# A change to a kernel

A Trainium2 kernel in Tile. Each change is traced through the code before it is run; then its result is given, and at the end why.

## The inputs

From the reference program:

~~~python
kernel_name = 'mk_xattn_seq_d4_seqx_r8_71b4a1'
~~~

The reference program's inputs, by name, type and shape:

~~~text
x: float32 [8, 256, 128]
ctx_512: float32 [8, 64, 64]
mask_BxSxS_ik0: int32 [8, 256, 256]
mask_Bx1xS2_if1: int32 [8, 1, 64]
L0_xattn_Wq: float32 [128, 128]
L0_xattn_Wk: float32 [128, 64]
L0_xattn_Wv: float32 [128, 64]
L0_xattn_Wo: float32 [128, 128]
L0_xattn_gate_w1: float32 [64, 192]
L0_xattn_gate_b1: float32 [64]
L0_xattn_gate_w2: float32 [1, 64]
L0_xattn_gate_b2: float32 [1]
L0_xattn_ent_w: float32 [1, 128]
L0_xattn_ent_b: float32 [1]
L0_xattn_ln_scale: float32 [128]
L0_xattn_ln_bias: float32 [128]
L0_xattn_mem_pos_embed: float32 [1, 64, 128]
L1_xattn_Wq: float32 [128, 128]
L1_xattn_bq: float32 [128]
L1_xattn_Wk: float32 [64, 128]
L1_xattn_bk: float32 [128]
L1_xattn_Wv: float32 [64, 128]
L1_xattn_bv: float32 [128]
L1_xattn_Wo: float32 [128, 128]
L1_xattn_bo: float32 [128]
L2_xattn_norm_g: float32 [128]
L2_xattn_norm_b: float32 [128]
L2_xattn_sa_kv: float32 [6, 128, 2048]
L2_xattn_sa_q: float32 [6, 128, 1024]
L2_xattn_sa_ow: float32 [6, 1024, 128]
L2_xattn_sa_ob: float32 [6, 128]
L2_xattn_ca_kv: float32 [6, 64, 2048]
L2_xattn_ca_q: float32 [6, 128, 1024]
L2_xattn_ca_ow: float32 [6, 1024, 128]
L2_xattn_ca_ob: float32 [6, 128]
L2_xattn_ff_w1: float32 [6, 128, 512]
L2_xattn_ff_b1: float32 [6, 512]
L2_xattn_ff_w2: float32 [6, 512, 128]
L2_xattn_ff_b2: float32 [6, 128]
L2_xattn_pre_g: float32 [6, 128]
L2_xattn_pre_b: float32 [6, 128]
L3_xattn_Wq: float32 [128, 128]
L3_xattn_bq: float32 [128]
L3_xattn_Wk: float32 [64, 128]
L3_xattn_bk: float32 [128]
L3_xattn_Wv: float32 [64, 128]
L3_xattn_bv: float32 [128]
L3_xattn_gamma: float32 [128]
L3_xattn_beta: float32 [128]
~~~

## The kernel

This version passes the check below. Parts that the changes do not touch are left out, as marked.

~~~python
from contextlib import ExitStack
import concourse.bass as bass
import concourse.tile as tile
from concourse import mybir
from concourse.masks import make_identity
from concourse._compat import with_exitstack
F32 = mybir.dt.float32
I32 = mybir.dt.int32
BF16 = mybir.dt.bfloat16
AF = mybir.ActivationFunctionType
ALU = mybir.AluOpType
AX = mybir.AxisListType
PSUM = bass.MemoryType.PSUM
P = 128
B, S, D = 8, 256, 128
M, DM = 64, 64
NL, H, HD, FF = 6, 16, 64, 512
HC = H * HD // P
NT = B * S // P
QT = S // P
BIG = 1.0e30
@with_exitstack
def tile_xattn_stack(ctx: ExitStack, tc: tile.TileContext, io, out: bass.AP):
    nc = tc.nc
    const = ctx.enter_context(tc.tile_pool(name="const", bufs=1))
    wpool = ctx.enter_context(tc.tile_pool(name="wpool", bufs=1))
    act = ctx.enter_context(tc.tile_pool(name="act", bufs=2))
    small = ctx.enter_context(tc.tile_pool(name="small", bufs=4))
    heap = ctx.enter_context(tc.tile_pool(name="heap", bufs=1))
    psum = ctx.enter_context(tc.tile_pool(name="psum", bufs=4, space=PSUM))
    counter = [0]
    def uniq(base):
        counter[0] += 1
        return f"{base}_{counter[0]}"
    def two_banks(base):
        return psum.tile([P, 1024], F32, tag="ps", name=uniq(base))
    def one_bank(base):
        return two_banks(base)[:, :512]
    def tp_tile():
        return one_bank("tp")
    def mm_tile():
        return one_bank("mm")
    def big(tag, bufs=4, shape=(P, 1024), dtype=F32):
        return heap.tile(list(shape), dtype, tag=tag, name=uniq(tag), bufs=bufs)
    def sb(shape, tag, bufs=2, pool=None):
        return (pool or act).tile(shape, F32, tag=tag, name=uniq(tag), bufs=bufs)
    def sm(shape, tag):
        return small.tile(shape, F32, tag=tag, name=uniq(tag))
    def load_const(name, shape):
        t_ = const.tile(shape, F32, tag=name, name=name)
        nc.sync.dma_start(out=t_, in_=io[name])
        return t_
    def bcast_rows(name, parts=P):
        v = io[name]
        t_ = const.tile([parts, v.shape[0]], F32, tag=name, name=name)
        nc.sync.dma_start(out=t_, in_=v.partition_broadcast(parts))
        return t_
    def column(name):
        v = io[name]
        t_ = const.tile([v.shape[0], 1], F32, tag=name, name=name)
        nc.sync.dma_start(out=t_, in_=v.unsqueeze(1))
        return t_
    room = {
        "first": [sb([P, 4096], "eTc", 2, heap), 0],
# ... lines 65 to 68 left out
    def place(where, n, rows=P):
        whole, used = room[where]
        room[where][1] = used + n
        assert used + n <= whole.shape[-1]
        return whole[:rows, used : used + n]
    def load_into(where, name, rows, n, queue=None):
        t_ = place(where, n, rows)
        (queue or nc.sync).dma_start(out=t_, in_=io[name])
        return t_
    def bcast_into(where, name):
        t_ = place(where, D)
        nc.sync.dma_start(out=t_, in_=io[name].partition_broadcast(P))
        return t_
    ident = const.tile([P, P], F32, tag="ident", name="ident")
    make_identity(nc, ident)
    t = const.tile([P, NT, D], F32, tag="t", name="t")
    x_v = io["x"].rearrange("b (j p) d -> p (b j) d", p=P)
    ctx2 = const.tile([P, B, M], F32, tag="ctx2", name="ctx2")
# ... lines 87 to 105 left out
    mask_in = []
    for i, tag in enumerate("kkqq"):
        mask_in.append(big(tag, shape=(P, 2, QT, S), dtype=I32))
        nc.sync.dma_start(out=mask_in[i], in_=mask_v[:, 2 * i : 2 * i + 2])
    ln0_g = column("L0_ln_scale")
# ... lines 111 to 120 left out
    norm_b = column("L2_norm_b")
    pre_g = load_const("L2_pre_gT", [D, NL])
    pre_b = load_const("L2_pre_bT", [D, NL])
    ff_b1 = load_const("L2_ff_b1T", [P, NL, FF // P])
    w3q = load_const("L3_Wq", [D, D])
    w3k = load_const("L3_Wk", [DM, D])
# ... lines 127 to 132 left out
    mhalf = const.tile([P, QT], F32, tag="mhalf", name="mhalf")
    nc.gpsimd.memset(mhalf, -0.5)
    ones = const.tile([B, P], F32, tag="ones", name="ones")
    nc.gpsimd.memset(ones, 1.0)
    tiny = const.tile([B, 1], F32, tag="tiny", name="tiny")
    nc.gpsimd.memset(tiny, 1e-9)
    hmask = const.tile([P, H], F32, tag="hmask", name="hmask")
    nc.gpsimd.memset(hmask, 1.0)
    nc.gpsimd.affine_select(
        out=hmask, in_=hmask, compare_op=ALU.is_ge, fill=0.0, base=0,
        pattern=[[-8, H]], channel_multiplier=1,
    )
    nc.gpsimd.affine_select(
        out=hmask, in_=hmask, compare_op=ALU.is_ge, fill=0.0, base=7,
        pattern=[[8, H]], channel_multiplier=-1,
    )
    hmask8 = const.tile([P, 8], F32, tag="hmask8", name="hmask8")
    for r in range(2):
        rows = slice(64 * r, 64 * r + 64)
        nc.vector.tensor_copy(hmask8[rows], hmask[rows, 8 * r : 8 * r + 8])
    cmask = const.tile([P, 4], F32, tag="cmask", name="cmask")
    nc.gpsimd.memset(cmask, 1.0)
    nc.gpsimd.affine_select(
        out=cmask, in_=cmask, compare_op=ALU.is_ge, fill=0.0, base=0,
        pattern=[[-32, 4]], channel_multiplier=1,
    )
    nc.gpsimd.affine_select(
        out=cmask, in_=cmask, compare_op=ALU.is_ge, fill=0.0, base=31,
        pattern=[[32, 4]], channel_multiplier=-1,
    )
    W = {}
    def load_sa(l):
        sk = sb([D, H * HD], "w_sk", 1, wpool)
        nc.sync.dma_start(out=sk, in_=io["L2_sa_kv"][l][:, : H * HD])
        sv = sb([D, 4, 2, 2 * HD], "w_sv", 1, wpool)
        sv_v = io["L2_sa_kv"][l][:, H * HD :].rearrange("p (g a x) -> p a g x", g=2, a=4)
        for a in range(4):
            nc.sync.dma_start(out=sv[:, a], in_=sv_v[:, a])
        sq = sb([D, H * HD], "w_sq", 1, wpool)
        nc.sync.dma_start(out=sq, in_=io["L2_sa_q"][l])
        sow = sb([P, HC, D], "w_sow", 1, wpool)
        nc.sync.dma_start(out=sow, in_=io["L2_sa_ow"][l].rearrange("(c p) d -> p c d", p=P))
        ob = sb([P, D], "w_sob", 1, wpool)
        nc.sync.dma_start(out=ob, in_=io["L2_sa_ob"][l].partition_broadcast(P))
        W["sa", l] = (sk, sv, sq, sow, ob)
    def load_ca(l):
        ckv = sb([P, H * HD], "w_ckv", 1, wpool)
        for i in range(2):
            nc.sync.dma_start(
                out=ckv[DM * i : DM * i + DM],
                in_=io["L2_ca_kv"][l][:, H * HD * i : H * HD * (i + 1)],
            )
        cq = sb([D, H * HD], "w_cq", 1, wpool)
        nc.sync.dma_start(out=cq, in_=io["L2_ca_q"][l])
        cow = sb([P, HC, D], "w_cow", 1, wpool)
        nc.sync.dma_start(out=cow, in_=io["L2_ca_ow"][l].rearrange("(c p) d -> p c d", p=P))
        ob = sb([P, D], "w_cob", 1, wpool)
        nc.sync.dma_start(out=ob, in_=io["L2_ca_ob"][l].partition_broadcast(P))
        W["ca", l] = (ckv, cq, cow, ob)
    def load_ff(l):
        w1 = sb([D, FF], "w_f1", 1, wpool)
        nc.sync.dma_start(out=w1, in_=io["L2_ff_w1"][l])
        w2 = sb([P, FF // P, D], "w_f2", 1, wpool)
        nc.sync.dma_start(out=w2, in_=io["L2_ff_w2"][l].rearrange("(c p) d -> p c d", p=P))
        ob = sb([P, D], "w_fb", 1, wpool)
        nc.sync.dma_start(out=ob, in_=io["L2_ff_b2"][l].partition_broadcast(P))
        W["ff", l] = (w1, w2, ob)
    dram = ctx.enter_context(tc.tile_pool(name="dram", bufs=1, space=bass.MemoryType.DRAM))
    mask_d = dram.tile([B, S, S], BF16, tag="mask_d", name="mask_d")
    mask_dv = mask_d.rearrange("b (x q) k -> b q x k", q=32)
    def load_mask(b):
        nm = act.tile([P, S // 32, S], BF16, tag="nm", name=uniq("nm"), bufs=2)
        for a in range(4):
            nc.sync.dma_start(out=nm[32 * a : 32 * a + 32], in_=mask_dv[b])
        return nm
    nm2 = const.tile([P, B, M], BF16, tag="nm2", name="nm2")
    nc.vector.memset(nm2, 0.0)
    ones0 = const.tile([P, 32], BF16, tag="ones0", name="ones0")
    nc.vector.memset(ones0, 0.0)
    nc.vector.memset(ones0[0:1], 1.0)
    def stats(xin, eps):
        st = sm([P, QT, 6], "st")
        mv = sm([P, QT, 2], "mv")
        for j in range(QT):
            nc.vector.bn_stats(st[:, j, :], xin[:, j, :])
            nc.vector.bn_aggr(mv[:, j, :], st[:, j, :])
        ve = sm([P, QT], "ve")
        nc.gpsimd.tensor_scalar(ve, mv[:, :, 1], eps, None, ALU.add)
        rstd = sm([P, QT], "rstd")
        nc.gpsimd.tensor_tensor(rstd, ve, mhalf, ALU.pow)
        return mv, rstd
    def tt(b):
        return t[:, QT * b : QT * (b + 1), :]
    plan = {}
    def at(tick, phase, fn):
        plan.setdefault(tick, []).append((phase, fn))
    def copy_to(out_, in_, on_vector=False):
        if on_vector:
            nc.vector.tensor_copy(out_, in_)
        else:
            nc.scalar.copy(out_, in_)
    def residual(b, bias):
        tb = sb([P, QT, D], "tb", 3)
        nc.gpsimd.tensor_tensor(
            tb, tt(b), bias.unsqueeze(1).to_broadcast([P, QT, D]), ALU.add
        )
        return tb
    def values_of(b, wvo):
        ps = two_banks("mm").rearrange("p (r k x) -> p r k x", r=2, k=2)
# ... lines 242 to 251 left out
        vw = big("v", shape=(P, 2, 2, 2, D))
        nc.scalar.copy(
            vw.rearrange("p r k g d -> p (r k g d)"), ps.rearrange("p r k x -> p (r k x)")
        )
        return vw
    def plan_weights_64(tick, qt, qT, keys, values, mask, take):
        tl = {}
        def scores():
            sc = two_banks("sc").rearrange("p (q x) -> p q x", q=4)
            if mask is None:
                for i in range(4):
                    for a in range(4):
# ... lines 264 to 273 left out
                        )
                tl["sc"] = sc.rearrange("p q x -> p (q x)")
                return
            for q in range(4):
# ... lines 278 to 285 left out
                for a in range(4):
# ... lines 287 to 289 left out
                    )
            tl["sc"] = sc.rearrange("p q x -> p (q x)")
        def lower():
            sc = tl.pop("sc")
            e = big("e", shape=(P, 16, M))
            nc.scalar.copy(e.rearrange("p h k -> p (h k)"), sc)
            m = sm([P, 16], "m16")
            nc.vector.tensor_reduce(m, sc.rearrange("p (h k) -> p h k", k=M), AX.X, ALU.max)
            nc.gpsimd.tensor_tensor(
                e, e, m.unsqueeze(2).to_broadcast([P, 16, M]), ALU.subtract
            )
            tl["e"] = e
        def exps():
            nc.scalar.activation(tl["e"], tl["e"], AF.Exp)
        def divide():
            r = sm([P, 16], "r16")
            nc.vector.tensor_reduce(r, tl["e"], AX.X, ALU.add)
            nc.vector.reciprocal(r, r)
            nc.gpsimd.tensor_tensor(
                tl["e"], tl["e"], r.unsqueeze(2).to_broadcast([P, 16, M]), ALU.mult
            )
        def turn():
            e = tl.pop("e").rearrange("p (q h) (k x) -> p (h k) q x", q=4, x=32)
            eT = big("k" if mask is None else "o", shape=(P, 8, 4, 32))
            for i in range(2):
                nc.vector.transpose(eT[:, 4 * i : 4 * i + 4], e[:, 4 * i : 4 * i + 4])
            tl["eT"] = eT
        def sums_by_head():
            ps = mm_tile()
            eT, vw = tl.pop("eT"), values()
            for k in range(2):
                for j in range(4):
                    nc.tensor.matmul(
                        ps[32 * j : 32 * j + 32, :P], lhsT=vw[:, 4 * k + j, :],
                        rhs=eT[:, 2 * j + k].rearrange("p q x -> p (q x)"),
                        start=(k == 0), stop=(k == 1),
                    )
            tl["oT"] = sb([P, P], "o0", 3)
            nc.scalar.copy(tl["oT"], ps[:, :P])
        def outputs():
            ps = mm_tile()
            nc.tensor.matmul(
                ps[:, :D], lhsT=tl.pop("oT"), rhs=S0["wo"], start=True, stop=True
            )
            take(ps)
        def sums():
            ps = mm_tile()
            eT, vw = tl.pop("eT"), values()
            for s in range(8):
                g, r, k = s // 4, s // 2 % 2, s % 2
                nc.tensor.matmul(
                    ps[:, :D], lhsT=eT[:, s].rearrange("p q x -> p (q x)"),
                    rhs=vw[:, r, k, g, :], start=(s == 0), stop=(s == 7),
                )
            take(ps)
        at(tick, 1, scores)
        at(tick, 2, lower)
        at(tick + 1, 2.4, divide)
        at(tick + 2, 2.5, turn)
        if mask is None:
            at(tick + 1, 2.05, exps)
            at(tick + 3, 3.0, sums_by_head)
            at(tick + 3, 4.6, outputs)
        else:
            at(tick, 8, exps)
            at(tick + 3, 3.0, sums)
    S0 = {}
    def keys(w, out_, bias=None):
        ps = mm_tile()
        nc.tensor.matmul(
            ps, lhsT=w, rhs=ctx_all.rearrange("p b m -> p (b m)"), start=True, stop=True
        )
        if bias is None:
            nc.vector.tensor_tensor(
                out_, ps.rearrange("p (b m) -> p b m", b=B),
                posT.unsqueeze(1).to_broadcast([D, B, M]), ALU.add,
            )
        else:
            nc.vector.tensor_scalar(
                out_, ps.rearrange("p (b m) -> p b m", b=B), bias, None, ALU.add
            )
    def small_keys(where, w, bias=None):
        out_ = place(where, B * M).rearrange("p (b m) -> p b m", b=B)
        keys(w, out_, bias)
        return out_
    xT = place("first", B * S)
    gate = const.tile([P, NT], F32, tag="gate", name="gate")
    flag = const.tile([P, B], F32, tag="flag", name="flag")
    nflag = const.tile([P, B], F32, tag="nflag", name="nflag")
    cg = const.tile([64, B], F32, tag="cg", name="cg")
    def turn_x(c):
        ps = tp_tile()
        for j in range(4):
            nc.tensor.transpose(ps[:, j * P : (j + 1) * P], t[:, 4 * c + j, :], ident)
        copy_to(xT[:, c * 512 : (c + 1) * 512], ps, c % 2 == 0)
    def keys_l0():
        S0["k0T"] = small_keys("second", w0k)
    def logits():
        esel = place("second", B * B).rearrange("p (a b) -> p a b", a=B)
        nc.vector.memset(esel, 0.0)
        for b in range(B):
            nc.vector.tensor_copy(esel[:, b, b : b + 1], entw)
        lg_ps = mm_tile()
        for b in range(B):
            nc.tensor.matmul(
                lg_ps[:B, :S], lhsT=esel[:, b, :], rhs=xT[:, b * S : (b + 1) * S],
                start=(b == 0), stop=(b == B - 1),
            )
        S0["lg"] = [big("e")]
        lg, aw, law = (S0["lg"][0][:B, i * S : (i + 1) * S] for i in range(3))
        nc.vector.tensor_scalar(lg, lg_ps[:B, :S], entb, None, ALU.add)
        lmax = sm([B, 1], "lmax")
        nc.vector.tensor_reduce(lmax, lg, AX.X, ALU.max, negate=True)
        lsum = sm([B, 1], "lsum")
        nc.scalar.activation(aw, lg, AF.Exp, bias=lmax, accum_out=lsum)
        nc.vector.reciprocal(lsum, lsum)
        nc.vector.tensor_scalar(aw, aw, lsum, None, ALU.mult)
        S0["lg"] += [aw, law]
    def entropy():
        _, aw, law = S0.pop("lg")
        nc.scalar.activation(law, aw, AF.Ln, bias=tiny)
        nc.vector.tensor_mul(law, law, aw)
        nent = sm([B, 1], "lmax")
        nc.vector.tensor_reduce(nent, law, AX.X, ALU.add)
        read = sm([B, 1], "read")
        nc.vector.tensor_scalar(read, nent, -1.0, None, ALU.is_lt)
        S0["rdiag"] = sm([B, B], "rdiag")
        nc.vector.tensor_scalar(S0["rdiag"], ident[:B, :B], read, None, ALU.mult)
    def pool_context():
        S0["pooled"] = sm([DM, B], "pooled")
        nc.vector.tensor_reduce(S0["pooled"], ctx_all, AX.X, ALU.add)
        nc.vector.tensor_scalar(S0["pooled"], S0["pooled"], 1.0 / M, None, ALU.mult)
    def gate_context():
        cg_ps = mm_tile()
        nc.tensor.matmul(cg_ps[:64, :B], lhsT=w1b, rhs=S0["pooled"], start=True, stop=True)
        nc.vector.tensor_scalar(cg, cg_ps[:64, :B], b1g, None, ALU.add)
    def gate_inputs():
        S0["h"] = []
        for half in range(2):
            ps = two_banks("mm")
            for i in range(2):
                c = 2 * half + i
                nc.tensor.matmul(
                    ps[:64, i * 512 : (i + 1) * 512], lhsT=w1a,
                    rhs=xT[:, c * 512 : (c + 1) * 512], start=True, stop=True,
                )
            S0["h"].append(ps)
    def gate_hidden():
        S0["hs"] = [big("k"), big("k")]
        for b in range(B):
            h = S0["hs"][b // 4][:64, (b % 4) * S : (b % 4 + 1) * S]
            ps = S0["h"][b // 4][:64, (b % 4) * S : (b % 4 + 1) * S]
            nc.scalar.activation(h, ps, AF.Sigmoid, bias=cg[:, b : b + 1])
            nc.vector.scalar_tensor_tensor(h, ps, cg[:, b : b + 1], h, ALU.add, ALU.mult)
    def gates():
        ps = mm_tile()
        for n in range(NT):
            nc.tensor.matmul(
                ps[:, n : n + 1], lhsT=S0["hs"][n // 8][:64, (n % 8) * P : (n % 8 + 1) * P],
                rhs=w2g, start=True, stop=True,
            )
        nc.scalar.activation(gate, ps[:, :NT], AF.Sigmoid, bias=b2g)
    def flags():
        ps = mm_tile()
        nc.tensor.matmul(ps[:, :B], lhsT=ones, rhs=S0["rdiag"], start=True, stop=True)
        nc.vector.tensor_copy(flag, ps[:, :B])
        nc.vector.tensor_scalar(nflag, flag, -1.0, 1.0, ALU.mult, ALU.add)
    def turn_outputs():
        perm = place("first", P)
        nc.gpsimd.tensor_copy(
            perm.rearrange("p (j a f) -> p j a f", j=4, a=4),
            ident.rearrange("p (a j f) -> p j a f", j=4, a=4),
        )
        ps = mm_tile()
        nc.tensor.matmul(ps[:, :D], lhsT=perm, rhs=w0o, start=True, stop=True)
        S0["wo"] = place("first", D)
        nc.vector.tensor_copy(S0["wo"], ps[:, :D])
    def fold_l1():
        scale = float(D) ** -0.5
        k1T = S0["k1T"] = small_keys("third", w1k, b1k)
        tps = tp_tile()
        nc.tensor.transpose(tps[:, :P], w1q, ident)
        wqT = place("second", P)
        nc.scalar.mul(wqT, tps[:, :P], scale)
        S0["wqT"] = wqT
    def fold_l1_keys():
        scale = float(D) ** -0.5
        k1T, wqT = S0["k1T"], S0["wqT"]
        ps = mm_tile()
        nc.tensor.matmul(
            ps, lhsT=wqT, rhs=k1T.rearrange("p b m -> p (b m)"), start=True, stop=True
        )
        S0["K1q"] = place("third", B * M).rearrange("p (b m) -> p b m", b=B)
        nc.scalar.copy(S0["K1q"].rearrange("p b m -> p (b m)"), ps)
        S0["bqb"] = place("fourth", P)
        nc.vector.tensor_scalar(S0["bqb"], b1q.to_broadcast([P, P]), scale, None, ALU.mult)
    def fold_l1_values():
        tps = tp_tile()
        nc.tensor.transpose(tps[:, :DM], w1v, ident[:DM, :DM])
        wvT = place("second", DM)
        nc.scalar.copy(wvT, tps[:, :DM])
        bvb = place("second", P)
        nc.vector.tensor_copy(bvb, b1v.to_broadcast([P, P]))
        S0["wvT"], S0["bvb"] = wvT, bvb
    def fold_l1_outputs():
        wvT, bvb = S0["wvT"], S0["bvb"]
        ps = two_banks("mm")
        nc.tensor.matmul(ps[:DM, :D], lhsT=wvT, rhs=w1o, start=True, stop=True)
        nc.tensor.matmul(ps[:, 512 : 512 + D], lhsT=bvb, rhs=w1o, start=True, stop=True)
        wvo = place("second", D)
        bvo = place("second", D)
        nc.scalar.copy(wvo[:DM], ps[:DM, :D])
        nc.scalar.copy(bvo, ps[:, 512 : 512 + D])
        S0["wvo1"], S0["bvo"] = wvo, bvo
    def values_l1():
        ps = two_banks("mm")
        for j in range(QT):
            for b in range(B):
# ... lines 508 to 510 left out
                )
        S0["VW1"] = sb([P, B, D], "AT", 1, heap)
        nc.vector.tensor_tensor(
            S0["VW1"], ps.rearrange("p (b d) -> p b d", b=B),
            S0["bvo"].unsqueeze(1).to_broadcast([P, B, D]), ALU.add,
        )
    def mask_keys():
        mi = big("q", dtype=I32)
        mi = mi[0:1, : B * M].rearrange("p (b m) -> p b m", b=B)
        nc.sync.dma_start(out=mi, in_=io["mask_Bx1xS2_if1"].rearrange("b o m -> o b m"))
        nc.vector.tensor_scalar(nm2[0:1], mi, 0.0, -BIG, ALU.is_equal, ALU.mult)
    mask_bf = []
    def mask(i):
        if i % 2 == 0:
            mask_bf.append(big("v", shape=(P, 4, QT, S), dtype=BF16))
        nc.vector.tensor_scalar(
            mask_bf[i // 2][:, 2 * (i % 2) : 2 * (i % 2) + 2], mask_in[i], 0.0, -BIG,
            ALU.is_equal, ALU.mult,
        )
    def store_masks():
        for i in range(2):
            nc.sync.dma_start(
                out=mask_d[4 * i : 4 * i + 4].rearrange("b (h p) k -> p b h k", p=P),
                in_=mask_bf[i],
            )
    def plan_start():
        at(-4, 0, lambda: turn_x(0))
        at(-4, 1, keys_l0)
        at(-4, 2, pool_context)
        for c in range(1, 4):
            at(0, 3.1 + 0.1 * c, lambda c=c: turn_x(c))
        at(0, 3.6, gate_context)
        at(1, 3.0, gate_inputs)
        at(1, 3.1, gate_hidden)
        at(1, 3.2, turn_outputs)
        for i in range(4):
            at(1, 8.5, lambda i=i: mask(i))
        at(1, 8.6, store_masks)
        at(2, 3.4, gates)
        at(2, 3.6, logits)
        at(3, 4, entropy)
        at(3, 4.1, fold_l1)
        at(4, 4, flags)
        at(4, 4.1, fold_l1_keys)
        at(5, 4, fold_l1_values)
        at(6, 4, fold_l1_outputs)
        at(7, 4, values_l1)
        at(16, 6, mask_keys)
    def plan_l0(b, T):
        st = {}
        def queries():
            ps = mm_tile()
            nc.tensor.matmul(
                ps[:, :S], lhsT=w0q, rhs=xT[:, b * S : (b + 1) * S], start=True, stop=True
            )
            st["q"] = sb([P, QT, D], "xn", 3).rearrange("p a d -> p (a d)")
            nc.scalar.mul(st["q"], ps[:, :S], 8.0 ** -0.5)
        def spread_keys():
            st["k"] = big("q", shape=(D, 8, M))
            nc.gpsimd.tensor_tensor(
                st["k"], S0["k0T"][:, b].unsqueeze(1).to_broadcast([D, 8, M]),
                hmask8.unsqueeze(2).to_broadcast([D, 8, M]), ALU.mult,
            )
        def make_values():
            ps = mm_tile()[:, : 2 * 32].rearrange("p (k x) -> p k x", k=2)
            for k in range(2):
                for a in range(4):
# ... lines 578 to 581 left out
                    )
            st["VW"] = big("v")[:, :256].rearrange("p (s x) -> p s x", x=32)
            nc.vector.tensor_tensor(
                st["VW"].rearrange("p s (a f) -> p s a f", a=4),
                ps.rearrange("p k (j f) -> p (k j) f", j=4).unsqueeze(2).to_broadcast(
                    [P, 8, 4, 8]
                ),
                cmask.unsqueeze(1).unsqueeze(3).to_broadcast([P, 8, 4, 8]), ALU.mult,
            )
        def add(qt, ps):
            if qt == 0:
                st["y"] = sb([P, QT, D], "y")
            n = QT * b + qt
            nc.vector.scalar_tensor_tensor(
                st["y"][:, qt, :], ps[:, :D], gate[:, n : n + 1], t[:, n, :], ALU.mult, ALU.add
            )
        def moments():
            mv, rstd = stats(st["y"], 1e-5)
            nm = sm([P, QT], "nm")
            nc.gpsimd.tensor_tensor(nm, mv[:, :, 0], rstd, ALU.mult)
            st["nm"], st["rstd"] = sm([P, QT], "nm0"), rstd
            nc.gpsimd.tensor_scalar(st["nm"], nm, -1.0, None, ALU.mult)
        def normal():
            y = st["y"]
            for j in range(QT):
                nc.scalar.activation(
                    y[:, j, :], y[:, j, :], AF.Identity, scale=st["rstd"][:, j : j + 1],
                    bias=st["nm"][:, j : j + 1],
                )
            st["kept"] = sb([P, QT, D], "tb", 3)
            nc.scalar.mul(st["kept"], tt(b), nflag[:, b : b + 1])
        def scaled():
            ps = tp_tile()
            y = st.pop("y")
            for j in range(QT):
                nc.tensor.transpose(ps[:, j * P : (j + 1) * P], y[:, j, :], ident)
            st["yT"] = sb([D, S], "tT", 5)
            nc.scalar.activation(st["yT"], ps[:, :S], AF.Identity, scale=ln0_g, bias=ln0_b)
        def mix():
            ps = tp_tile()
            yT = st.pop("yT")
            for j in range(QT):
                nc.tensor.transpose(
                    ps[:, j * P : (j + 1) * P], yT[:, j * P : (j + 1) * P], ident
                )
            nc.vector.scalar_tensor_tensor(
                tt(b), ps[:, :S].rearrange("p (a d) -> p a d", a=QT), flag[:, b : b + 1],
                st.pop("kept"), ALU.mult, ALU.add,
            )
        at(T - 2, 3.3, queries)
        at(T - 2, 7, spread_keys)
        at(T + 2, 3.2, make_values)
        for qt in range(QT):
            plan_weights_64(
                T + qt, qt, lambda: st["q"], lambda: st["k"], lambda: st["VW"], None,
                lambda ps, qt=qt: add(qt, ps),
            )
        at(T + 4, 6, moments)
        at(T + 5, 2.95, normal)
        at(T + 5, 4.8, scaled)
        at(T + 6, 4.7, mix)
    def plan_l1(b, T):
        st = {}
        def trans():
            ps = tp_tile()
            for j in range(QT):
                nc.tensor.transpose(ps[:, j * P : (j + 1) * P], tt(b)[:, j, :], ident)
            st["tT"] = sb([D, S], "tT", 5)
            nc.scalar.copy(st["tT"], ps[:, :S])
            st["tb"] = residual(b, b1o)
        def weights():
            sc = mm_tile()
            for j in range(QT):
                nc.tensor.matmul(
                    sc[:, j * M : (j + 1) * M], lhsT=st["tT"][:, j * P : (j + 1) * P],
                    rhs=S0["K1q"][:, b, :], start=True, stop=False,
                )
                nc.tensor.matmul(
                    sc[:, j * M : (j + 1) * M], lhsT=S0["bqb"], rhs=S0["k1T"][:, b, :],
                    start=False, stop=True,
                )
            nm = sm([P, QT], "nm1")
            nc.vector.tensor_reduce(
                nm, sc[:, :P].rearrange("p (j k) -> p j k", j=QT), AX.X, ALU.max, negate=True
            )
            st["e"] = sb([P, P], "e1")
            st["r"] = sm([P, QT], "r1")
            for j in range(QT):
                nc.scalar.activation(
                    st["e"][:, j * M : (j + 1) * M], sc[:, j * M : (j + 1) * M], AF.Exp,
                    bias=nm[:, j : j + 1], accum_out=st["r"][:, j : j + 1],
                )
        def turn():
            nc.vector.reciprocal(st["r"], st["r"])
            tps = tp_tile()
            nc.tensor.transpose(tps[:, :P], st.pop("e"), ident)
            st["eT"] = sb([P, P], "o0", 3)
            nc.scalar.copy(st["eT"], tps[:, :P])
        def values():
            ps = two_banks("mm").rearrange("p (j x) -> p j x", j=QT)
            eT = st.pop("eT")
            for j in range(QT):
                rows = slice(j * M, (j + 1) * M)
                nc.tensor.matmul(
                    ps[:, j, :D], lhsT=eT[rows, :], rhs=S0["VW1"][rows, b, :],
                    start=True, stop=True,
                )
            for j in range(QT):
                nc.vector.scalar_tensor_tensor(
                    t[:, QT * b + j, :], ps[:, j, :D], st["r"][:, j : j + 1], st["tb"][:, j, :],
                    ALU.mult, ALU.add,
                )
        for n, step in enumerate((trans, weights, turn, values)):
            at(T + n, 4.5 - 0.1 * n, step)
    def ahead(b, stats_at, normal_at, tT_at, g, bias, st, on_scalar=True):
        def moments():
            st["mv"] = sm([P, QT, 2], "mv")
            for j in range(QT):
                six = sm([P, 6], "six")
                nc.vector.bn_stats(six, tt(b)[:, j, :])
                nc.vector.bn_aggr(st["mv"][:, j, :], six)
        def scales():
            mv = st["mv"]
            ve = sm([P, QT], "ve")
            nc.gpsimd.tensor_scalar(ve, mv[:, :, 1], 1e-5, None, ALU.add)
            st["rstd"] = sm([P, QT], "rstd")
            nc.gpsimd.tensor_tensor(st["rstd"], ve, mhalf, ALU.pow)
            if on_scalar:
                nm = sm([P, QT], "nm")
                nc.gpsimd.tensor_tensor(nm, mv[:, :, 0], st["rstd"], ALU.mult)
                st["nm"] = sm([P, QT], "nm2")
                nc.gpsimd.tensor_scalar(st["nm"], nm, -1.0, None, ALU.mult)
        def normal():
            st["xn"] = sb([P, QT, D], "xn", 3)
            for j in range(QT):
                if on_scalar:
                    nc.scalar.activation(
                        st["xn"][:, j, :], tt(b)[:, j, :], AF.Identity,
                        scale=st["rstd"][:, j : j + 1], bias=st["nm"][:, j : j + 1],
                    )
                else:
                    nc.vector.tensor_scalar(
                        st["xn"][:, j, :], tt(b)[:, j, :], st["mv"][:, j, 0:1],
                        st["rstd"][:, j : j + 1], ALU.subtract, ALU.mult,
                    )
        def trans():
            ps = tp_tile()
            xn = st.pop("xn")
            for j in range(QT):
                nc.tensor.transpose(ps[:, j * P : (j + 1) * P], xn[:, j, :], ident)
            st["tT"] = sb([D, S], "tT", 5)
            nc.scalar.activation(st["tT"], ps[:, :S], AF.Identity, scale=g, bias=bias)
        at(*stats_at, moments)
        at(stats_at[0], 8.4, scales)
        at(*normal_at, normal)
        at(*tT_at, trans)
    def plan_sa(l, b, T):
        st = {"q": [], "k": [], "v": [], "oT": [], "eT": []}
        def project(w, tag, scale, c4, on_vector):
            res = big(tag, shape=(P, HC // 2, S))
            ps = two_banks("mm")
# ... lines 743 to 754 left out
        def project_v(half_):
# ... lines 756 to 767 left out
            st["v"].append(res)
        def plan_weights(tick, second, g, jj):
            tl = {}
            def scores():
# ... lines 772 to 783 left out
            def exps():
# ... lines 785 to 798 left out
                tl["e"], tl["rs"] = e, rs
            def divide():
                e, rs = tl["e"], tl["rs"]
                nc.vector.reciprocal(rs, rs)
                for i in range(4):
                    nc.gpsimd.tensor_scalar(
                        e[:, i, :], e[:, i, :], rs[:, i : i + 1], 1.0, ALU.mult, ALU.mult
                    )
            def turn():
                e = tl.pop("e")
                if len(st["eT"]) <= g:
                    st["eT"].append(sb([P, 2, 8, 8, 32], "eTc", 2, heap))
                eT = st["eT"][g]
                for r in range(2):
                    nc.vector.transpose(
                        eT[:, r, :, 2 * jj : 2 * jj + 2, :],
                        e[:, 2 * r : 2 * r + 2, :].rearrange("p j (k x) -> p k j x", x=32),
                    )
# ... lines 817 to 819 left out
            at(tick + second, 2.2 if second else 8.1, turn)
        def values(g):
            ops = [two_banks("mm").rearrange("p (a x) -> p a x", a=2) for _ in range(2)]
            for kb in range(8):
                for a in range(4):
                    for r in range(2):
                        rows = slice(32 * a, 32 * a + 32)
                        nc.tensor.matmul(
                            ops[a // 2][r * HD : (r + 1) * HD, a % 2, :S],
                            lhsT=st["v"][kb // 4][
                                rows, kb % 4, (2 * g + r) * HD : (2 * g + r + 1) * HD
                            ],
                            rhs=st["eT"][g][rows, r, kb].rearrange("p a x -> p (a x)"),
                            start=(kb == 0), stop=(kb == 7),
                        )
            oT = big("o", shape=(P, HC // 2, S))
            st["oT"].append(oT)
            for i in range(2):
                copy_to(oT[:, 2 * i : 2 * i + 2, :], ops[i][:, :, :S], i == 0)
        def out_proj():
            sow = W["sa", l][3]
            st["ps"] = mm_tile()
            for j in range(QT):
                for c in range(HC):
                    nc.tensor.matmul(
                        st["ps"][:, j * D : (j + 1) * D],
                        lhsT=st["oT"][c // 4][:, c % 4, j * P : (j + 1) * P],
                        rhs=sow[:, c, :], start=(c == 0), stop=(c == HC - 1),
                    )
        def add_out():
            nc.vector.tensor_add(
                tt(b), st.pop("ps")[:, :S].rearrange("p (a d) -> p a d", a=QT), st["tb"]
            )
        def res():
            st["tb"] = residual(b, W["sa", l][4])
        def mask():
            st["nm"] = load_mask(b)
# ... lines 857 to 872 left out
    def plan_ca_weights(l, T):
        st = {}
        W["fold", l] = st
        def turned(i):
            w = W["ca", l][i]
            z = big("o", shape=(P, 4, HC, 32))
            nc.vector.transpose(z, w.rearrange("p (c j x) -> p j c x", j=4, x=32))
            zd = dram.tile([4, 32, 4, HC * 32], F32, tag="wd", name=uniq("wd"), bufs=2)
            for j in range(4):
                nc.sync.dma_start(
                    out=zd[j].rearrange("b i x -> i b x"),
                    in_=z[:, j].rearrange("p c x -> p (c x)"),
                )
            W["cab", l, i] = zd
        def fetched(i):
            w = W["ca", l][i]
            nc.sync.dma_start(out=w, in_=W.pop(("cab", l, i)).rearrange("j b i x -> (j b) (i x)"))
            st[i] = w.rearrange("p (i c x) -> p i c x", i=4, x=32)
        def regrouped():
            st["kvT"] = big("o", shape=(P, HC, 4, 32))
            nc.gpsimd.tensor_copy(st["kvT"].rearrange("p c i x -> p i c x"), st[0])
        def folded(name, part, w, scale=None):
            def fn():
                tiles = [two_banks("mm").rearrange("p (c d) -> p c d", c=HC) for _ in range(2)]
                res = sb([P, HC, D], name, 1, heap)
                for c in range(HC):
                    for r in range(2):
# ... lines 900 to 907 left out
                for r in range(2):
                    rows = slice(r * HD, (r + 1) * HD)
                    if scale is None:
                        nc.scalar.copy(res[rows], tiles[r][rows])
                    else:
                        nc.scalar.mul(res[rows], tiles[r][rows], scale)
                st[name] = res
# ... lines 915 to 918 left out
        at(T + 1, 8.05, regrouped)
        at(T + 2, 3.6, folded("AT", 0, lambda c: st[1][:, :, c, :], HD ** -0.5))
        at(T + 3, 3.6, folded("WVO", 1, lambda c: W["ca", l][2][:, c, :]))
    keys_of = {}
    def plan_ca(l, b, T):
        st = {}
        fold = W["fold", l]
        def keys_both():
            res = [big("q", shape=(D, 4, 4, M)) for _ in range(2)]
            for g in range(2):
                ps = two_banks("mm").rearrange("p (r a x) -> p r a x", r=2, a=4)
                for a in range(4):
                    for r in range(2):
                        rows = slice(r * DM, (r + 1) * DM)
                        nc.tensor.matmul(
                            ps[:, r, a, :], lhsT=fold["AT"][rows, 4 * g + a, :],
                            rhs=ctx2[rows, b : b + 2, :].rearrange("p b m -> p (b m)"),
                            start=True, stop=True,
                        )
                for i in range(2):
                    nc.scalar.copy(
                        res[i][:, :, 2 * g : 2 * g + 2, :].rearrange("p a r k -> p r a k"),
                        ps[:, :, :, i * M : (i + 1) * M],
                    )
            keys_of[b], keys_of[b + 1] = res
        def make_values():
            st["VW"] = values_of(b, fold["WVO"])
        def res():
            st["tb"] = residual(b, W["ca", l][3])
        ahead(b, (T - 4, 6), (T - 3, 2.95), (T - 2, 2.9), norm_g, norm_b, st)
        if b % 2 == 0:
            at(T - 2, 3.7, keys_both)
        at(T + 2, 3.2, make_values)
        at(T + 2, 7, res)
        def add(qt, ps):
            nc.vector.tensor_add(t[:, QT * b + qt, :], ps[:, :D], st["tb"][:, qt, :])
        for qt in range(QT):
            plan_weights_64(
                T + qt, qt, lambda: st["tT"], lambda: keys_of[b], lambda: st["VW"],
                nm2[:, b].unsqueeze(1).to_broadcast([P, 4, M]), lambda ps, qt=qt: add(qt, ps),
            )
    def plan_ff(l, b, T, T_second):
        st = {}
        def first():
            w1 = W["ff", l][0]
            hT = big("o", shape=(P, FF // P, S))
            ps = two_banks("mm")
            for c in range(FF // P):
                nc.tensor.matmul(
                    ps[:, c * S : (c + 1) * S], lhsT=w1[:, c * P : (c + 1) * P], rhs=st["tT"],
                    start=True, stop=True,
                )
            for c in range(FF // P):
                nc.scalar.activation(
                    hT[:, c, :], ps[:, c * S : (c + 1) * S], AF.Relu, bias=ff_b1[:, l, c : c + 1]
                )
            st["hT"] = hT
            st["tb"] = residual(b, W["ff", l][2])
        def second():
            w2 = W["ff", l][1]
            ps = mm_tile()
            hT = st.pop("hT")
            for j in range(QT):
                for c in range(FF // P):
                    nc.tensor.matmul(
                        ps[:, j * D : (j + 1) * D], lhsT=hT[:, c, j * P : (j + 1) * P],
                        rhs=w2[:, c, :], start=(c == 0), stop=(c == FF // P - 1),
                    )
            nc.vector.tensor_add(
                tt(b), ps[:, :S].rearrange("p (a d) -> p a d", a=QT), st["tb"]
            )
        ahead(b, (T - 3, 6), (T - 2, 3.3), (T - 1, 2.9), pre_g[:, l : l + 1], pre_b[:, l : l + 1], st)
        at(T, 3.1, first)
        at(T_second, 3.2, second)
    out_v = out.rearrange("b (j p) d -> b p j d", p=P)
    def plan_l3(b, T):
        st = {}
        def trans():
            ps = tp_tile()
            for j in range(QT):
                nc.tensor.transpose(ps[:, j * P : (j + 1) * P], tt(b)[:, j, :], ident)
            st["tT"] = sb([D, S], "tT", 5)
            nc.scalar.copy(st["tT"], ps[:, :S])
        def project():
            ps = mm_tile()
            nc.tensor.matmul(ps[:, :S], lhsT=w3q, rhs=st.pop("tT"), start=True, stop=True)
            nc.tensor.matmul(
                ps[:M, S : S + D], lhsT=ctx2[:DM, b], rhs=w3v, start=True, stop=True
            )
            st["q"] = sb([D, S], "q1")
            nc.vector.tensor_scalar(
                st["q"], ps[:, :S], b3q, float(D) ** -0.5, ALU.add, ALU.mult
            )
            st["v"] = sb([M, D], "v1")
            nc.vector.tensor_add(st["v"], ps[:M, S : S + D], b3v)
        def weights():
            sc = mm_tile()
            nc.tensor.matmul(sc[:M, :S], lhsT=S0["k3T"][:, b], rhs=st.pop("q"), start=True, stop=True)
            nm = sm([M, 1], "nm3")
            nc.vector.tensor_reduce(nm, sc[:M, :S], AX.X, ALU.max, negate=True)
            st["e"] = sb([M, S], "tT", 5)
            st["rs"] = sm([M, 1], "rs3")
            nc.scalar.activation(st["e"], sc[:M, :S], AF.Exp, bias=nm, accum_out=st["rs"])
        def values():
            v, rs = st.pop("v"), st.pop("rs")
            nc.vector.reciprocal(rs, rs)
            nc.vector.tensor_scalar(v, v, rs, None, ALU.mult)
            ps = mm_tile()
            for j in range(QT):
                nc.tensor.matmul(
                    ps[:, j * D : (j + 1) * D], lhsT=st["e"][:, j * P : (j + 1) * P], rhs=v,
                    start=True, stop=True,
                )
            y = st["y"] = sb([P, QT, D], "y")
            nc.vector.tensor_add(y, ps[:, :S].rearrange("p (a d) -> p a d", a=QT), tt(b))
            st["norm"] = stats(y, 1e-6)
        def finish():
            y, (mv, rstd) = st.pop("y"), st.pop("norm")
            for j in range(QT):
                nc.vector.tensor_scalar(
                    y[:, j, :], y[:, j, :], mv[:, j, 0:1], rstd[:, j : j + 1],
                    ALU.subtract, ALU.mult,
                )
            nc.gpsimd.tensor_tensor(y, y, ln3_g.unsqueeze(1).to_broadcast([P, QT, D]), ALU.mult)
            nc.gpsimd.tensor_tensor(y, y, ln3_b.unsqueeze(1).to_broadcast([P, QT, D]), ALU.add)
            nc.sync.dma_start(out=out_v[b], in_=y)
        for n, step in enumerate((trans, project, weights, values, finish)):
            at(T + n, 4.5 - 0.1 * n, step)
    at(0, -1, lambda: load_sa(0))
    at(8, -1, lambda: load_ca(0))
    at(8, -0.9, lambda: load_ff(0))
    plan_start()
    for b in range(B):
        plan_l0(b, 2 * b)
        plan_l1(b, 2 * b + 7)
    T0 = 2 * B + 1
    for l in range(NL):
        T_ca = T0 + 4 * B
        T_next = T_ca + 2 * B
        for b in range(B):
            plan_sa(l, b, T0 + 4 * b)
        plan_ca_weights(l, T_ca - 6)
        for b in range(B):
            plan_ca(l, b, T_ca + 2 * b)
            T_ff = T_ca + 2 * b + 7
            plan_ff(l, b, T_ff, T_ff + (2 if l + 1 < NL else 1))
        if l > 0:
            at(T0 + 8, -1, lambda l=l: load_ff(l))
        if l + 1 < NL:
            at(T_ca + 4, -1, lambda l=l: load_sa(l + 1))
            at(T_next + 1, -1, lambda l=l: load_ca(l + 1))
        T0 = T_next
    def keys_l3():
        S0["k3T"] = sb([D, B, M], "AT", 1, heap)
        keys(w3k, S0["k3T"], b3k)
    at(T_ca + 11, 3.9, keys_l3)
    for b in range(B):
        plan_l3(b, T_ca + 2 * b + 9)
    engines = (
        mybir.EngineType.PE, mybir.EngineType.DVE, mybir.EngineType.Activation,
        mybir.EngineType.Pool,
    )
    order = mybir.DependencyInfo(mybir.DependencyClass.NoSync, mybir.DependencyReason.DATA)
    last = {}
    for tick in sorted(plan):
        for _, fn in sorted(plan[tick], key=lambda item: item[0]):
            traced = nc.cur_bb.bb.instructions
            start = len(traced)
            fn()
            for ins in nc.cur_bb.bb.instructions[start:]:
                if ins.engine not in engines:
                    continue
                if ins.engine in last:
                    tc.add_manual_dep(ins, last[ins.engine].name, order, reason="plan")
                last[ins.engine] = ins
def _layout(x):
    import numpy as np
    def T(a):
        return np.ascontiguousarray(np.asarray(a).T)
    a = {
# ... lines 1099 to 1112 left out
        "L2_pre_bT": T(x["L2_xattn_pre_b"]),
        "L2_ff_b1T": np.transpose(np.reshape(x["L2_xattn_ff_b1"], (NL, FF // P, P)), (2, 0, 1)),
    }
    for name in ("gate_b1", "gate_b2", "ent_b", "ln_scale", "ln_bias"):
# ... lines 1117 to 1125 left out
def kernel(**inputs):
    import concourse.bacc as _bacc
    import concourse.tile as _tile
    from concourse import mybir as _mybir
    from concourse.bass_utils import run_bass_kernel_spmd as _run
    nc = _bacc.Bacc("TRN2", target_bir_lowering=False, num_devices=1)
    arrays, io = {}, {}
    for name, a in _layout(inputs).items():
        arrays[f"in_{name}_dram"] = a
        io[name] = nc.dram_tensor(
            f"in_{name}_dram", a.shape, _mybir.dt.from_np(a.dtype), kind="ExternalInput"
        ).ap()
    out = nc.dram_tensor("out_0_dram", (B, S, D), F32, kind="ExternalOutput").ap()
# ... lines 1139 to 1143 left out
~~~

## The check

Each version is built for the chip and then run in the instruction-level simulator with its race detector on. The run must end, and the outputs must be finite and agree with the reference within bounds. A version can fail by a data race, a semaphore race, a deadlock, NaN or inf, wrong values, a read of memory that it has not written, or a refusal by the build. The simulator fills memory that was never written with NaN and refuses most reads of bytes that still belong to an earlier tile. Tile gives a tile its slot at its first write; tiles of one tag take their slots in the order in which the code first writes them, while other ready work may be reordered; a deadlock over slots is found when the kernel is built.

## Change 1, to the kernel above

~~~diff
--- before.py
+++ after.py
@@ -160,6 +160,8 @@
         out=cmask, in_=cmask, compare_op=ALU.is_ge, fill=0.0, base=31,
         pattern=[[32, 4]], channel_multiplier=-1,
     )
+    cones = const.tile([P, 4, 8], F32, tag="cones", name="cones")
+    nc.gpsimd.tensor_copy(cones, cmask.unsqueeze(2).to_broadcast([P, 4, 8]))
     W = {}
     def load_sa(l):
         sk = sb([D, H * HD], "w_sk", 1, wpool)
@@ -315,17 +317,22 @@
                 nc.vector.transpose(eT[:, 4 * i : 4 * i + 4], e[:, 4 * i : 4 * i + 4])
             tl["eT"] = eT
         def sums_by_head():
-            ps = mm_tile()
+            ps = two_banks("mm").rearrange("p (i x) -> p i x", i=2)
             eT, vw = tl.pop("eT"), values()
-            for k in range(2):
-                for j in range(4):
-                    nc.tensor.matmul(
-                        ps[32 * j : 32 * j + 32, :P], lhsT=vw[:, 4 * k + j, :],
-                        rhs=eT[:, 2 * j + k].rearrange("p q x -> p (q x)"),
-                        start=(k == 0), stop=(k == 1),
-                    )
+            for i in range(2):
+                for k in range(2):
+                    for j in range(4):
+                        nc.tensor.matmul(
+                            ps[32 * j : 32 * j + 32, i, :P],
+                            lhsT=cones.rearrange("p a f -> p (a f)") if i == 0
+                            else vw[:, 4 * k + j, :],
+                            rhs=eT[:, 2 * j + k].rearrange("p q x -> p (q x)"),
+                            start=(k == 0), stop=(k == 1),
+                        )
+            r = sb([P, P], "r0", 2)
+            nc.vector.reciprocal(r, ps[:, 0, :P])
             tl["oT"] = sb([P, P], "o0", 3)
-            nc.scalar.copy(tl["oT"], ps[:, :P])
+            nc.vector.tensor_tensor(tl["oT"], ps[:, 1, :P], r, ALU.mult)
         def outputs():
             ps = mm_tile()
             nc.tensor.matmul(
@@ -344,14 +351,15 @@
             take(ps)
         at(tick, 1, scores)
         at(tick, 2, lower)
-        at(tick + 1, 2.4, divide)
-        at(tick + 2, 2.5, turn)
         if mask is None:
             at(tick + 1, 2.05, exps)
-            at(tick + 3, 3.0, sums_by_head)
-            at(tick + 3, 4.6, outputs)
+            at(tick + 1, 2.5, turn)
+            at(tick + 2, 3.0, sums_by_head)
+            at(tick + 2, 4.6, outputs)
         else:
             at(tick, 8, exps)
+            at(tick + 1, 2.4, divide)
+            at(tick + 2, 2.5, turn)
             at(tick + 3, 3.0, sums)
     S0 = {}
     def keys(w, out_, bias=None):
@@ -555,7 +563,7 @@
         at(5, 4, fold_l1_values)
         at(6, 4, fold_l1_outputs)
         at(7, 4, values_l1)
-        at(16, 6, mask_keys)
+        at(15, 6, mask_keys)
     def plan_l0(b, T):
         st = {}
         def queries():
@@ -630,16 +638,16 @@
             )
         at(T - 2, 3.3, queries)
         at(T - 2, 7, spread_keys)
-        at(T + 2, 3.2, make_values)
+        at(T + 1, 3.2, make_values)
         for qt in range(QT):
             plan_weights_64(
                 T + qt, qt, lambda: st["q"], lambda: st["k"], lambda: st["VW"], None,
                 lambda ps, qt=qt: add(qt, ps),
             )
-        at(T + 4, 6, moments)
-        at(T + 5, 2.95, normal)
-        at(T + 5, 4.8, scaled)
-        at(T + 6, 4.7, mix)
+        at(T + 3, 6, moments)
+        at(T + 4, 2.95, normal)
+        at(T + 4, 4.8, scaled)
+        at(T + 5, 4.7, mix)
     def plan_l1(b, T):
         st = {}
         def trans():
@@ -957,7 +965,7 @@
                 T + qt, qt, lambda: st["tT"], lambda: keys_of[b], lambda: st["VW"],
                 nm2[:, b].unsqueeze(1).to_broadcast([P, 4, M]), lambda ps, qt=qt: add(qt, ps),
             )
-    def plan_ff(l, b, T, T_second):
+    def plan_ff(l, b, T, T_second, steps=None):
         st = {}
         def first():
             w1 = W["ff", l][0]
@@ -987,8 +995,9 @@
             nc.vector.tensor_add(
                 tt(b), ps[:, :S].rearrange("p (a d) -> p a d", a=QT), st["tb"]
             )
-        ahead(b, (T - 3, 6), (T - 2, 3.3), (T - 1, 2.9), pre_g[:, l : l + 1], pre_b[:, l : l + 1], st)
-        at(T, 3.1, first)
+        first_at, *steps = steps or (3.1, (T - 3, 6), (T - 2, 3.3), (T - 1, 2.9))
+        ahead(b, *steps, pre_g[:, l : l + 1], pre_b[:, l : l + 1], st)
+        at(T, first_at, first)
         at(T_second, 3.2, second)
     out_v = out.rearrange("b (j p) d -> b p j d", p=P)
     def plan_l3(b, T):
@@ -1019,10 +1028,12 @@
             st["e"] = sb([M, S], "tT", 5)
             st["rs"] = sm([M, 1], "rs3")
             nc.scalar.activation(st["e"], sc[:M, :S], AF.Exp, bias=nm, accum_out=st["rs"])
+        def divide():
+            rs = st.pop("rs")
+            nc.vector.reciprocal(rs, rs)
+            nc.vector.tensor_scalar(st["v"], st["v"], rs, None, ALU.mult)
         def values():
-            v, rs = st.pop("v"), st.pop("rs")
-            nc.vector.reciprocal(rs, rs)
-            nc.vector.tensor_scalar(v, v, rs, None, ALU.mult)
+            v = st.pop("v")
             ps = mm_tile()
             for j in range(QT):
                 nc.tensor.matmul(
@@ -1042,16 +1053,21 @@
             nc.gpsimd.tensor_tensor(y, y, ln3_g.unsqueeze(1).to_broadcast([P, QT, D]), ALU.mult)
             nc.gpsimd.tensor_tensor(y, y, ln3_b.unsqueeze(1).to_broadcast([P, QT, D]), ALU.add)
             nc.sync.dma_start(out=out_v[b], in_=y)
-        for n, step in enumerate((trans, project, weights, values, finish)):
-            at(T + n, 4.5 - 0.1 * n, step)
+        at(T, 0.5, trans)
+        at(T, 4.5, project)
+        at(T + 1, 4.3, weights)
+        at(T + 1, 8.6, divide)
+        at(T + 2, 4.2, values)
+        at(T + 3, 4.1, finish)
     at(0, -1, lambda: load_sa(0))
     at(8, -1, lambda: load_ca(0))
     at(8, -0.9, lambda: load_ff(0))
     plan_start()
     for b in range(B):
         plan_l0(b, 2 * b)
-        plan_l1(b, 2 * b + 7)
-    T0 = 2 * B + 1
+        plan_l1(b, 2 * b + 6)
+    T0 = 2 * B
+    T_end = {}
     for l in range(NL):
         T_ca = T0 + 4 * B
         T_next = T_ca + 2 * B
@@ -1061,7 +1077,18 @@
         for b in range(B):
             plan_ca(l, b, T_ca + 2 * b)
             T_ff = T_ca + 2 * b + 7
-            plan_ff(l, b, T_ff, T_ff + (2 if l + 1 < NL else 1))
+            if l + 1 < NL:
+                plan_ff(l, b, T_ff, T_ff + 2)
+            elif b < B - 2:
+                plan_ff(l, b, T_ff, T_ff + 1)
+            else:
+                T_ff -= b - B + 3
+                done = T_ca + 2 * b + 4
+                plan_ff(
+                    l, b, T_ff, T_ff + 1,
+                    (4.6, (done, 6), (done, 8.7), (T_ff, 2.9)),
+                )
+            T_end[b] = T_ff + 1
         if l > 0:
             at(T0 + 8, -1, lambda l=l: load_ff(l))
         if l + 1 < NL:
@@ -1069,11 +1096,11 @@
             at(T_next + 1, -1, lambda l=l: load_ca(l + 1))
         T0 = T_next
     def keys_l3():
-        S0["k3T"] = sb([D, B, M], "AT", 1, heap)
+        S0["k3T"] = big("k", shape=(D, B, 2 * M))[:, :, :M]
         keys(w3k, S0["k3T"], b3k)
-    at(T_ca + 11, 3.9, keys_l3)
+    at(T_ca + 6, 3.9, keys_l3)
     for b in range(B):
-        plan_l3(b, T_ca + 2 * b + 9)
+        plan_l3(b, T_end[b] + 1)
     engines = (
         mybir.EngineType.PE, mybir.EngineType.DVE, mybir.EngineType.Activation,
         mybir.EngineType.Pool,
~~~

### Trace

1. The diff, hunk by hunk.
 - `cones`: new const tile [128, 4, 8] F32, 128 B per partition, filled by GpSimd from `cmask`.
 - `sums_by_head`: one two-bank "ps" tile, a denominator pass in bank half 0 and a value pass in half 1; new tag "r0"; the evacuation moves to VectorE.
 - `plan_weights_64`: without a mask, `divide` is gone and `turn`, `sums_by_head` and `outputs` come one tick earlier.
 - `mask_keys`: tick 16 to 15.
 - `plan_l0`: `make_values`, `moments`, `normal`, `scaled` and `mix` all one tick earlier.
 - `plan_ff`: an optional `steps` argument.
 - `plan_l3`: `divide` split out of `values`; new ticks.
 - Driver: `plan_l1` at 2b+6, `T0 = 2 * B`, `T_end`, later FF placement for the last two batches.
 - `k3T`: tag "AT" to tag "k", at `T_ca + 6`; `plan_l3` at `T_end[b] + 1`.

2. `cones`. `cmask` is finished by its second `affine_select` before the copy is traced, so Tile has the producer. Input and output are in SBUF, legal for GpSimd. Flattened, column 8a+f holds 1 on partitions 32a to 32a+31. Closed.

3. Does the denominator match the numerator? `VW` is laid out [P, 8, (a f)] and multiplied by `cmask` over a, so for row 32j+8a+f the value pass takes the 32 partitions of block a, from `eT[:, 2 * j + k]` with k = 0, 1. The ones pass uses the same columns with the same a, so row 32j+8a+f of half 0 is the sum over 2 x 32 = 64 keys of that head. `lower` still subtracts the per-head maximum, so a sum is at least 1 and the reciprocal is finite. Closed.

4. PSUM in `sums_by_head`. For i=0 the outputs start at bank 0, for i=1 at column 512, the other 2 KiB bank. For i=0, k=0, j=0..3 each `start` matmul covers quadrant j only; k=1 then accumulates there. The Trainium skill's PSUM page says `first_mm` clears the bank on the quadrants written, so groups in different quadrants are independent. `reciprocal` reads one PSUM tensor; `tensor_tensor` reads one from PSUM and `r` from SBUF, within the one-PSUM-input limit. Tile orders both reads behind the matmuls. Closed.

5. The shifted weights, b=0, T=0, qt=0: `scores` (0,1), `lower` (0,2), `exps` (1,2.05), `turn` (1,2.5), `make_values` (1,3.2), `sums_by_head` (2,3.0), `outputs` (2,4.6). For qt=1 all of these but `make_values` come one tick later, ending at (3,4.6). `st["VW"]` exists before (2,3.0). `add` reads `gate`, written by `gates` at (2,3.4), before (2,4.6). `moments` at (3,6) follows qt=1's add at (3,4.6). Closed. The `scores` and `make_values` bodies are partly left out, which does not affect these ticks.

6. Which start-up products do the earlier `plan_l0` steps read? `normal` contains `nc.scalar.mul(st["kept"], tt(b), nflag[:, b : b + 1])`, and `mix` reads `flag[:, b : b + 1]`. Both tiles come from `const.tile` with no fill at creation. Their only printed writers are in `flags`: `nc.vector.tensor_copy(flag, ps[:, :B])` and `nc.vector.tensor_scalar(nflag, flag, -1.0, 1.0, ...)`.
 `flags` is placed by `at(4, 4, flags)`, and the diff leaves that line unchanged.
 For b=0 the call is `plan_l0(0, 0)`, so `at(T + 4, 2.95, normal)` is tick 4, phase 2.95. The driver traces `sorted(plan[tick], key=lambda item: item[0])`: within tick 4, 2.95 comes before 4. Before the change `normal` was at (5, 2.95), behind (4, 4).

7. Could something reorder or save that read? Tile's dependencies follow access history in traced order. At (4, 2.95) `nflag` has no earlier access, so the ScalarE `mul` gets no edge from a producer; the later VectorE write is a write after a read and must follow it. Reordering therefore cannot put the write first. A middle batch, b=3 with T=6, has `normal` at (10, 2.95), well after `flags`; the last, b=7 with T=14, at (18, 2.95). Only b=0 is hit. `mix` for b=0 is at (5, 4.7), after (4, 4), so `flag` is in order. `kept` for b=0 would be `t` times unwritten bytes and would flow into `tt(0)`.
 The left-out lines 87 to 105, 111 to 120 and 127 to 132 lie before `nflag` is created under that name, so they cannot fill it. Finding: a read of `nflag` before any write.

8. The remaining start-up products. `plan_l1(0, 6)`: `trans` (6,4.5) follows `mix` (5,4.7); `weights` (7,4.4) reads `K1q` and `bqb` from (4,4.1); `values` (9,4.2) reads `VW1` from (7,4). In order. `mask_keys` at 15 only needs to precede the first cross-attention, after tick 48. Closed.

9. FF of the last layer. For b=6, `T_ff` = T_ca+19-1 = T_ca+18 and `done` = T_ca+16; for b=7, T_ca+21-2 = T_ca+19 and `done` = T_ca+18. The last cross-attention sum for b is at (T_ca+2b+1+3, 3.0) = (`done`, 3.0). Then `moments` (done,6), `scales` (done,8.4), `normal` (done,8.7), `trans` (T_ff,2.9), `first` (T_ff,4.6). In order.

10. `plan_l3`. For b=0, `T_end` is T_ca+8, so it starts at T_ca+9: `trans` 0.5, `project` 4.5, `weights` (T_ca+10, 4.3), reading `k3T` from (T_ca+6, 3.9). `divide` at 8.6 follows `weights`, which fills `rs`. b=7 starts at T_ca+21, after `second` at T_ca+20. In order.
 `k3T` is 8 x 128 x 4 = 4096 B, the same as other "k" tiles. The printed cross-attention turn uses "o" and the keys "q", so no printed line needs a "k" slot after it; `project` is left out in part, but its self-attention work belongs to earlier ticks.

11. Weighing. Everything but step 6 holds. The early `nflag` read is certain on every schedule, because traced order fixes it. NaN in `kept` and then in `tt(0)` would be a consequence; the unwritten read itself comes first. Whether the builder rejects the slotless tile or the simulator catches the read, the cause is memory not yet written. The forecast is a failure by a read of never-written memory.

Verdict before the run: it reads memory that it has not written, or goes out of bounds (chance of passing: 3 in 100).

### Result

The version deadlocked.

~~~text
DeadlockException: Deadlock detected!
Tile k_37_300 (needed by I-309, InstActivation from kernel.py::450) is waiting for a slot of tag 'k' of pool 'heap' (bufs=4); all of that tag's slots are held by k_33_290, k_36_299, k_5_107, k_6_109.
Tile mm_47_366 (needed by I-367, InstMatmult from kernel.py::325) is waiting for a slot of tag 'ps' of pool 'psum' (bufs=4); all of that tag's slots are held by mm_35_296, mm_38_318, mm_39_321, sc_43_340.
Tile w_sk_970_6405 (needed by I-6406, InstDMACopy from kernel.py::168) is waiting for a slot of tag 'w_sk' of pool 'wpool' (bufs=1); all of that tag's slots are held by w_sk_15_205.
Tile w_sv_971_6407 (needed by I-6408, InstDMACopy from kernel.py::172) is waiting for a slot of tag 'w_sv' of pool 'wpool' (bufs=1); all of that tag's slots are held by w_sv_16_207.
Tile w_sq_972_6412 (needed by I-6413, InstDMACopy from kernel.py::174) is waiting for a slot of tag 'w_sq' of pool 'wpool' (bufs=1); all of that tag's slots are held by w_sq_17_212.
Tile w_sow_973_6414 (needed by I-6415, InstDMACopy from kernel.py::176) is waiting for a slot of tag 'w_sow' of pool 'wpool' (bufs=1); all of that tag's slots are held by w_sow_18_214.
Tile w_sob_974_6416 (needed by I-6417, InstDMACopy from kernel.py::178) is waiting for a slot of tag 'w_sob' of pool 'wpool' (bufs=1); all of that tag's slots are held by w_sob_19_216.
Tile w_ckv_1251_7851 (needed by I-7852, InstDMACopy from kernel.py::183) is waiting for a slot of tag 'w_ckv' of pool 'wpool' (bufs=1); all of that tag's slots are held by w_ckv_158_874.
Tile w_cq_1252_7854 (needed by I-7855, InstDMACopy from kernel.py::188) is waiting for a slot of tag 'w_cq' of pool 'wpool' (bufs=1); all of that tag's slots are held by w_cq_159_877.
Tile w_cow_1253_7856 (needed by I-7857, InstDMACopy from kernel.py::190) is waiting for a slot of tag 'w_cow' of pool 'wpool' (bufs=1); all of that tag's slots are held by w_cow_160_879.
[cut]
~~~

## Trying a fix

The first two lines carry the deadlock. Tag "k" has four slots: `k_5_107` and `k_6_109` are the first two `mask_in` tiles, `k_33_290` is the first `eT`, and `k_36_299` is `gate_hidden`'s first tile. Its second, `k_37_300`, gets none. `at(tick + 1, 2.5, turn)` moved that `eT` ahead of `gate_hidden` at (1, 3.1). The mask tiles are freed at (1, 8.5), behind `gate_hidden` in VectorE order. The `eT` is freed by `sums_by_head`, whose `mm_47_366` waits for PSUM slots such as `mm_35_296`, still unread. The weight lines printed before the cut follow from this stall. The masks must be converted before `turn`; undoing the earlier `turn` would undo part of the change. Step 6's unwritten `nflag` is a second slip: `flags` must precede `normal` at (4, 2.95).

~~~diff
--- before.py
+++ after.py
@@ -553,5 +553,5 @@
         at(1, 3.2, turn_outputs)
         for i in range(4):
-            at(1, 8.5, lambda i=i: mask(i))
+            at(1, 2.3, lambda i=i: mask(i))
         at(1, 8.6, store_masks)
         at(2, 3.4, gates)
@@ -559,5 +559,5 @@
         at(3, 4, entropy)
         at(3, 4.1, fold_l1)
-        at(4, 4, flags)
+        at(4, 2.9, flags)
         at(4, 4.1, fold_l1_keys)
         at(5, 4, fold_l1_values)
~~~

With the masks at (1, 2.3), tag "k" holds one `eT` and two gate tiles in tick 1, and four tiles after the `turn` at (2, 2.5), before `sums_by_head` and `gates` release three. Tag "v" holds three at most there. `flags` at (4, 2.9) follows `entropy` at (3, 4) and needs one PSUM tile briefly. The remaining risk is the left-out self-attention schedule and the space for "r0"; the printed counts elsewhere fit. Chance of passing: 83 in 100.

The patched version passed the check.

The run confirms that the one deadlock, over `k` and PSUM slots together, is gone, and that the check finds no unwritten read; the version was not run on a chip. The patch cures both faults by order. "The masks must be converted before `turn`" is too strong: any phase before `gate_hidden` at (1, 3.1) leaves `k` slots enough, and only masks 0 and 1 hold that tag. VectorE now does `turn` and its part of `gate_hidden` behind all four conversions. The `flags` hunk was not tested alone.

## Why change 1 failed

Two rules decide the case: a tag has `bufs` slots, given at first write, and the driver's `NoSync` edges hold each engine in `engines` to traced order, so a release traced behind a blocked instruction on the same engine cannot come. Before the change, `turn` at (2, 2.5) came after the masks were freed, so tick 1 held four tiles. The second fault follows traced order too: a read traced before a tile's first write gets no producer.

On a chip. The build stops while the instructions are being ordered, so no program exists and nothing reaches a chip.

The trace in hindsight. Step 5 went wrong: it listed `turn` at (1, 2.5) and closed on data order without counting `k` slots. Step 10 met the tag but weighed only `k3T`. Step 11's "Everything but step 6 holds" is therefore false, and its forecast named the wrong failure. Two smaller slips did not decide the run. Step 1 says "later FF placement", but `T_ff -= b - B + 3` moves b=6 and b=7 earlier by 1 and 2 ticks, as the numbers of step 9 show. Step 8 puts the first cross-attention after tick 48, but its `scores` are at (48, 1).

The tags and phases that the count needs were all printed, and so was the engine chain.

Step 6's finding stands as a second fault. The build stopped on the slots, so how that read would be reported was not seen. The patched version does not have it: `flags` at (4, 2.9) precedes `normal` at (4, 2.95).

To carry over. When a change moves a tile's first write to an earlier tick, count that tag's live tiles from the new tick on against `bufs`. For each holder, check whether its last reader is queued behind the waiting instruction or depends on it through another engine or tag.
